# A change to a kernel

A Trainium2 kernel in Tile. Each change is traced through the code before it is run; then its result is given, and at the end why.

## The inputs

From the reference program:

~~~python
kernel_name = 'mk_adaln_ffn_d1_seqx_r4_637a3e'
_drawn_inputs = setup_inputs
def setup_inputs(seed: int=0):
    np.random.seed(seed)
    _w = jnp.asarray
    def _rec_inputs():
        import jax
        import jax.numpy as jnp
        _rk = jax.random.key(seed)
        x = -0.000125 + 0.9999 * jax.random.normal(jax.random.fold_in(_rk, 1), (32, 64, 256), jnp.float32)
        _lenS = 64 - jax.random.randint(jax.random.fold_in(_rk, 7), (32,), 0, max(1, 64 // 4) + 1, jnp.int32)
        _lenS2 = 64 - jax.random.randint(jax.random.fold_in(_rk, 8), (32,), 0, max(1, 64 // 4) + 1, jnp.int32)
        cond_1024 = jax.random.uniform(jax.random.fold_in(_rk, 11), (32, 256), jnp.float32, 0.0, 0.999927)
        return (x, cond_1024)
    x, cond_1024 = _rec_inputs()
    def _L0_cond_setup():
        import jax, jax.numpy as jnp
        import numpy as np
        DT = 0.001
        key = jax.random.key(seed)
        k1, k2 = jax.random.split(key)
        inputs = jax.random.normal(k1, (16, 512, 256), dtype=jnp.float32)
        initial_state = jax.random.uniform(k2, (16, 256), dtype=jnp.float32)
        return {'inputs': inputs, 'initial_state': initial_state}
    _L0_cond_all = _L0_cond_setup()
    _L0_cond_in = {k: v for k, v in _L0_cond_all.items() if k in ()}
    del _L0_cond_all
    def _L0_ffn_setup():
        import jax, jax.numpy as jnp
        import numpy as np
        HID, FFN, E, K = (256, 1024, 8, 2)
        CAP_FACTOR = 1.25
        key = jax.random.key(seed)
        k1, k2, k3, k4 = jax.random.split(key, 4)
        B, T = (4, 512)
        x = jax.random.normal(k1, (B, T, HID), dtype=jnp.float32)
        router_w = jax.random.normal(k2, (E, HID), dtype=jnp.float32) * 0.02
        w1 = jax.random.normal(k3, (E, HID, FFN), dtype=jnp.float32) * 0.02
        w2 = jax.random.normal(k4, (E, FFN, HID), dtype=jnp.float32) * 0.02
        return {'x': x, 'router_w': router_w, 'w1': w1, 'w2': w2}
    _L0_ffn_all = _L0_ffn_setup()
    _L0_ffn_in = {k: v for k, v in _L0_ffn_all.items() if k in ('router_w', 'w1', 'w2')}
    del _L0_ffn_all
    return {'x': x, 'cond_1024': cond_1024, 'L0_ffn_router_w': _L0_ffn_in['router_w'], 'L0_ffn_w1': _L0_ffn_in['w1'], 'L0_ffn_w2': _L0_ffn_in['w2']}
def setup_inputs(seed=0):
    import zlib
    import numpy as np
    out = dict(_drawn_inputs(seed))
    spreads = {}
    factors = {}
    for name, (base, spread) in spreads.items():
        noise = np.random.default_rng([zlib.crc32(name.encode()), seed]).standard_normal(out[name].shape)
        drawn = base * np.exp(spread * noise) if base else spread * noise
        out[name] = jnp.asarray(drawn.astype(out[name].dtype))
    for name, factor in factors.items():
        out[name] = (out[name] * factor).astype(out[name].dtype)
    return out
~~~

## The kernel

This version passes the check below. Parts that the changes do not touch are left out, as marked.

~~~python
from contextlib import ExitStack
import concourse.bass as bass
import concourse.tile as tile
from concourse import mybir
from concourse._compat import with_exitstack
from concourse.ap import dram_disjoint_views
from concourse.masks import make_identity, make_upper_triangular
F32 = mybir.dt.float32
BF16 = mybir.dt.bfloat16
I32 = mybir.dt.int32
U32 = mybir.dt.uint32
AF = mybir.ActivationFunctionType
ALU = mybir.AluOpType
AX = mybir.AxisListType
PSUM = bass.MemoryType.PSUM
DT = 0.001
INV_DT = 999.99995
TINY = 2.0**-126
CAP_FACTOR = 1.25
def tiles_at_most(N, E, K):
    return (K * N + E * 127) // 128
@with_exitstack
# ... lines 23 to 31 left out
):
    nc = tc.nc
    P = 128
    B, T, H = x.shape
    E, _, FF = w1.shape
    N = B * T
    NB = N // P
    HC = H // P
    FC = FF // P
    WE = HC * FF
    assert WE == FC * H
    of = out.rearrange("b t h -> (b t) h")
    const = ctx.enter_context(tc.tile_pool(name="const", bufs=1))
    wpool = ctx.enter_context(tc.tile_pool(name="weights", bufs=1))
    dram = ctx.enter_context(tc.tile_pool(name="dram", bufs=1, space=bass.MemoryType.DRAM))
    cond_sb = const.tile([B, H], F32, name="cond_sb")
    nc.scalar.dma_start(cond_sb, cond)
    x_sb = const.tile([P, NB, H], F32, name="x_sb")
# ... lines 50 to 52 left out
    rw_sb = const.tile([E, H], F32, name="rw_sb")
    nc.scalar.dma_start(rw_sb, router_w)
    w2_sb = wpool.tile([P, E * WE], F32, name="w2_sb")
# ... lines 56 to 65 left out
    spk_dram = dram.tile([N, H], F32, name="spk_dram")
    y_dram = dram.tile([tiles_at_most(N, E, 2) * P, H], F32, name="y_dram")
    shape = (B, T, H, E, FF)
    bad_i = const.tile([P, 1], I32, name="bad_i")
# ... lines 70 to 78 left out
SB = 32
RE = 32
@with_exitstack
def sparse(ctx, tc, xf, x_sb, cond_sb, rw_sb, w1r, w2_sb, out, bad_i, shape):
    nc = tc.nc
    P = 128
    B, T, H, E, FF = shape
    K = 2
    N = B * T
    NB = N // P
    HC = H // P
    FC = FF // P
    WE = HC * FF
    CAP = max(1, int(CAP_FACTOR * N / E * K))
    JT = NB * SB // P
    BT = NB // JT
    W = 2
    JW = JT // W
    BW = NB // W
    D = P // RE
    Q = E // D
    FAR = 4096.0
    assert E * H <= FAR
    FEW = 2.0**100
    UP = 128.0
    TOP = 512.0
    sc = ctx.enter_context(tc.tile_pool(name="sc", bufs=1))
# ... lines 106 to 110 left out
    warm = sc.tile([P, 4], F32, name="warm")
    nc.vector.memset(warm, 0.0)
    nc.scalar.activation(warm, warm, AF.Sqrt)
    zero = sc.tile([P, 1], F32, name="zero")
    nc.vector.memset(zero, 0.0)
    busy = sc.tile([P, 512], BF16, name="busy")
    nc.vector.memset(busy, 0.0)
    selc = sc.tile([3 * B, B], BF16, name="selc")
    selt = sc.tile([3 * B, B, T], BF16, name="selt")
    nc.gpsimd.memset(selc, 0.0)
    def diagonal(ap, base, value):
        nc.gpsimd.affine_select(
            out=ap,
            in_=ap,
            compare_op=ALU.not_equal,
            fill=value,
            base=base,
            pattern=[[-1, ap.shape[1]]],
            channel_multiplier=1,
        )
    def iota(out, pattern, base=0, channel_multiplier=0):
        nc.gpsimd.iota(
            out,
            pattern=pattern,
            base=base,
            channel_multiplier=channel_multiplier,
            allow_small_or_imprecise_dtypes=True,
        )
    for c in range(3):
        diagonal(selc[c * B : (c + 1) * B, :], 0, 1.0)
    trib = sc.tile([P, P], F32, name="trib")
# ... lines 142 to 147 left out
    hid = sc.tile([P, HC], I32, name="hid")
    nc.gpsimd.iota(hid, pattern=[[P, HC]], base=0, channel_multiplier=1)
    hsq = sc.tile([P, HC], I32, name="hsq")
    hlo = sc.tile([P, HC], I32, name="hlo")
    hhi = sc.tile([P, HC], I32, name="hhi")
    nc.gpsimd.tensor_tensor(hsq, hid, hid, ALU.mult)
    C = E + 2
    rwc = sc.tile([P, HC, 3, C + 2], BF16, name="rwc")
    dm = sc.tile([P, P], BF16, name="dm")
# ... lines 157 to 161 left out
    tri = sc.tile([P, P], BF16, name="tri")
    make_upper_triangular(nc, tri)
    tri_up = sc.tile([P, P], BF16, name="tri_up")
    tri_next = sc.tile([P, P], BF16, name="tri_next")
# ... lines 166 to 173 left out
    iota_s = sc.tile([P, SB, BT], BF16, name="iota_s")
    iota(iota_s, [[1, SB], [0, BT]], base=1 + int(UP))
    ident = sc.tile([P, P], F32, name="ident")
    make_identity(nc, ident)
    turn_r = sc.tile([P, SB, BT], F32, name="turn_r")
    iota(turn_r, [[1, SB], [SB, BT]])
    block_r = sc.tile([1, SB, BT], F32, name="block_r")
    iota(block_r, [[0, SB], [1, BT]])
    one = sc.tile([1, 1], F32, name="one")
# ... lines 183 to 186 left out
    bias = sc.tile([P, C], BF16, name="bias")
    nc.gpsimd.memset(bias, 0.0)
    nc.gpsimd.memset(bias[0:1, E : E + 2], FEW)
    ones = sc.tile([P, P], BF16, name="ones")
    nc.gpsimd.memset(ones, 1.0)
    turn = sc.tile([P, 2], F32, name="turn")
    trs = sc.tile([P, P], BF16, name="trs")
    top = sc.tile([P, P], BF16, name="top")
    nc.gpsimd.memset(top, 0.0)
    diagonal(top, 0, TOP)
    iota_r = sc.tile([P, RE, JW], F32, name="iota_r")
    iota(iota_r, [[1, RE], [0, JW]], base=1 + int(TOP))
    info = sc.tile([P, JT, 4], BF16, name="info")
    nc.gpsimd.memset(info[:, :, 2], 1.0)
    w1_row = sc.tile([P, Q, 2], F32, name="w1_row")
    for d in range(D):
        iota(w1_row[d * RE : (d + 1) * RE], [[D * H, Q], [int(FAR), 2]], base=d * H)
    rwt = sc.tile([P, HC, E], F32, name="rwt")
    rtmp = sc.tile([P, HC, E], F32, name="rtmp")
    def pieces(eng, out3, of, tmp):
        eng.tensor_copy(out3[0], of)
        eng.tensor_tensor(tmp, of, out3[0], ALU.subtract)
        eng.tensor_copy(out3[1], tmp)
        eng.tensor_tensor(tmp, tmp, out3[1], ALU.subtract)
        eng.tensor_copy(out3[2], tmp)
    def bc(ap, n):
        return ap.unsqueeze(2).to_broadcast([P, ap.shape[1], n])
    gp = ctx.enter_context(tc.tile_pool(name="gp", bufs=1))
    w1g = gp.tile([P, W, Q, 2, FF], F32, name="w1g")
    def clear(w, q):
        nc.scalar.copy(w1g[:, w, q, 1, :], zero[:, 0:1].to_broadcast([P, FF]))
    big = ctx.enter_context(tc.tile_pool(name="big", bufs=1))
    work = ctx.enter_context(tc.tile_pool(name="work", bufs=6))
    fw = ctx.enter_context(tc.tile_pool(name="fw", bufs=2))
    psum = ctx.enter_context(tc.tile_pool(name="psum", bufs=1, space=PSUM))
    wide = [psum.tile([P, 512], F32, name=f"wide{i}") for i in range(4)]
    mid = [psum.tile([P, 512], F32, name=f"mid{i}") for i in range(2)]
    small = [psum.tile([P, 512], F32, name=f"small{w}") for w in range(W)]
    used = {}
    def few(bank, cols):
        used[id(bank)] = used.get(id(bank), 0) + cols
        return bank[:, 512 - used[id(bank)] : 512 - used[id(bank)] + cols]
    tell = nc.tensor.matmul
    spun = [0]
    def spin(n, cols=512):
        for _ in range(n):
            spun[0] += 1
            nc.tensor.matmul(wide[spun[0] % 2][:, :cols], busy[:, :P], busy[:, :cols], start=True, stop=True)
    con = big.tile([3 * B, H], BF16, name="con")
    ctmp = big.tile([B, H], F32, name="ctmp")
    ge = big.tile([P, NB, H], BF16, name="ge")
    sums = big.tile([P, NB], BF16, name="sums")
    nb = P // T
    def state(i):
        return wide[i % 4][:, :H]
    rels = [None] * NB
    def steps(i, n=1):
        rel = work.tile([P, n, H], F32, name=f"rel{n}")
        nc.scalar.activation(rel, x_sb[:, i : i + n, :], AF.Relu, scale=DT)
        for r in range(n):
            rels[i + r] = rel[:, r, :]
    def summed_up(i):
        nc.tensor.matmul(state(i), trib, rels[i], start=True, stop=False)
    def begun(i):
        nc.tensor.matmul(
            state(i),
            selt[:, i * nb : (i + 1) * nb, :].rearrange("p b t -> p (b t)"),
            con,
            start=False,
            stop=True,
        )
    def floor(i):
        nc.vector.tensor_scalar(
            ge[:, i, :], state(i), 1.0, None, ALU.is_ge, ALU.add, accum_out=sums[:, i : i + 1]
        )
    sel = big.tile([P, JT, SB, BT], BF16, name="sel")
    nxt = big.tile([P, JT, SB, BT], BF16, name="nxt")
    seld = big.tile([P, JT, SB, BT], BF16, name="seld")
    spt = big.tile([P, JT, HC, P], BF16, name="spt")
    best = big.tile([P, JT, 8], F32, name="best")
    oh = big.tile([P, W, E, JW], BF16, name="oh")
    valid = big.tile([P, JT], BF16, name="valid")
    sq = big.tile([P, JT], F32, name="sq")
    root = big.tile([P, JT], F32, name="root")
    gap = big.tile([P, JT], F32, name="gap")
    rk_w, lg_w, tok_w = [None] * W, [None] * W, [None] * W
    NH = 3
    cum = [None] * NH
    hit = [big.tile([P, Q, D, RE, JW], BF16, name=f"hit{n}") for n in range(NH)]
    more = big.tile([P, E, JW], BF16, name="more")
    most = big.tile([P, JW], F32, name="most")
    over = big.tile([P, JW], BF16, name="over")
    far = big.tile([P, W, Q], F32, name="far")
    idx = [
        [[big.tile([P, 1], U32, name=f"idx{w}{q}{k}") for k in range(2)] for q in range(Q)] for w in range(W)
    ]
    def slots_to_rows(n, q, j):
        return hit[n][:, q, :, :, j].rearrange("p d r -> p (d r)")
    def tiles(n):
        return range(JW) if n < 2 else range(JW, JT)
    members = ((0,), (1, 2))
    def strike(n, q):
        nc.vector.tensor_tensor(
            hit[n][:, q],
            cum[n][:, q * D : (q + 1) * D, :].unsqueeze(2).to_broadcast([P, D, RE, JW]),
            iota_r.unsqueeze(1).to_broadcast([P, D, RE, JW]),
            ALU.is_equal,
        )
    def chain(w, between):
        bs, js = slice(w * BW, (w + 1) * BW), slice(w * JW, (w + 1) * JW)
# ... lines 297 to 299 left out
        live = big.tile([P, BW], BF16, name=f"live{w}")
# ... lines 301 to 307 left out
        for j in range(JW):
            t = w * JW + j
            for n, out in enumerate((sel, nxt)):
                nc.vector.tensor_tensor(
                    out[:, t],
                    rk[:, n, j, :].unsqueeze(1).to_broadcast([P, SB, BT]),
                    iota_s,
                    ALU.is_equal,
                )
            nc.vector.tensor_tensor(seld[:, t], sel[:, t], nxt[:, t], ALU.subtract)
            sp = mid[j][:, : HC * P].rearrange("p (c s q) -> p c s q", c=HC, q=BT)
            for c in range(HC):
                for q in range(BT):
                    nc.tensor.matmul(
                        sp[:, c, :, q],
                        ge[:, t * BT + q, c * P : (c + 1) * P],
                        seld[:, t, :, q],
                        start=True,
                        stop=True,
                    )
        for j in range(JW):
            copy = nc.vector.tensor_copy if j == 0 else nc.scalar.copy
            copy(spt[:, w * JW + j].rearrange("p c s -> p (c s)"), mid[j][:, : HC * P])
        between("spikes")
        ps = few(other_bank, JW * C).rearrange("p (j c) -> p j c", c=C)
        pv = few(mid[0], JW * 2).rearrange("p (j c) -> p j c", c=2)
        lg_w[w] = ps
        for j in range(JW):
            tell(ps[:, j], ones, bias, start=True, stop=False)
            for c in range(HC):
                for n in range(3):
                    k = E if n else C
                    tell(
                        ps[:, j, :k],
                        spt[:, w * JW + j, c, :],
                        rwc[:, c, n, :k],
                        start=False,
                        stop=(c, n) == (HC - 1, 2),
                    )
            for c in range(HC):
                for n in range(2):
                    tell(
                        pv[:, j, n:],
                        spt[:, w * JW + j, c, :],
# ... lines 352 to 356 left out
        s1 = pv[:, :, 0]
        nc.scalar.activation(sq[:, js], s1, AF.Square)
        for j in range(JW):
            nc.vector.max(out=best[:, w * JW + j, :], in_=ps[:, j])
        nc.vector.tensor_tensor(
            oh[:, w].rearrange("p e j -> p j e"), ps[:, :, :E], bc(best[:, js, K - 1], E), ALU.is_ge
        )
        for n in members[w]:
            src = more if n == 1 else oh[:, w]
            before = ((more, 0), (more, 1), (oh[:, 1], 0)) if w else ((oh[:, 0], 0),)
            if n == 1:
                before = before[:1]
            cum[n] = few(one_bank, E * JW).rearrange("p (e j) -> p e j", j=JW)
            flat = cum[n].rearrange("p e j -> p (e j)")
            tell(flat, trs, src.rearrange("p e j -> p (e j)"), start=True, stop=False)
            tell(flat, top, src.rearrange("p e j -> p (e j)"), start=False, stop=False)
            for i, (of, j) in enumerate(before):
                last = i == len(before) - 1
                if n == 2 and of is more:
                    tell(
                        cum[n], ones, of[:, :, j : j + 1].to_broadcast([P, E, JW]), start=False, stop=last
                    )
                else:
                    tell(cum[n][:, :, 1], ones, of[:, :, j], start=False, stop=last)
        nc.vector.tensor_tensor(root[:, js], pv[:, :, 1], sq[:, js], ALU.subtract)
        nc.scalar.activation(root[:, js], root[:, js], AF.Relu)
        nc.scalar.activation(root[:, js], root[:, js], AF.Sqrt, scale=0.25)
        between("places")
        nc.vector.tensor_scalar(info[:, js, 3], ps[:, :, E], -2.0 * FEW, None, ALU.is_le)
        strike(members[w][-1], 0)
        nc.vector.scalar_tensor_tensor(info[:, js, 0], s1, 0.5, root[:, js], ALU.mult, ALU.add)
        if w:
            strike(members[w][0], 0)
        nc.vector.tensor_tensor(info[:, js, 1], s1, info[:, js, 0], ALU.subtract)
        ri = few(mid[1], Q * 4).rearrange("p (q c) -> p q c", c=4)
        want = [(n, j) for n in members[w] for j in range(JW)]
        for q in range(Q):
            for s in (slice(0, 1), slice(1, 4)):
                for n, j in want:
                    tell(
                        ri[:, q, s],
                        slots_to_rows(n, q, j),
# ... lines 399 to 412 left out
            for k in range(2):
                nc.gpsimd.indirect_dma_start(
                    out=w1g[:, w, q, k, :],
                    out_offset=None,
                    in_=w1r,
                    in_offset=bass.IndirectOffsetOnAxis(ap=idx[w][q][k], axis=0),
                    bounds_check=E * H - 1,
                    oob_is_err=False,
                )
            between(f"rows{q}")
    place = sc.tile([P, 1], BF16, name="place")
    iota(place, [[1, 1]], channel_multiplier=1)
    blk_j = sc.tile([P, JT], F32, name="blk_j")
    iota(blk_j, [[BT, JT]])
    iota_p = sc.tile([P, P], BF16, name="iota_p")
    iota(iota_p, [[1, P]], base=1)
    iota_o = sc.tile([P, P], F32, name="iota_o")
    iota(iota_o, [[1, P]], base=1)
    own = sc.tile([P, D], F32, name="own")
# ... lines 432 to 434 left out
    what = sc.tile([P, JT, 3], BF16, name="what")
    nc.gpsimd.memset(what[:, :, 2], 1.0)
    xlim = sc.tile([P, 1], F32, name="xlim")
    nc.gpsimd.memset(xlim, -0.9 / (T * DT))
    flag = sc.tile([P, 10], BF16, name="flag")
    nc.gpsimd.memset(flag, 0.0)
    blk = sc.tile([P, JT], F32, name="blk")
    tok1 = sc.tile([P, JT], F32, name="tok1")
    spin(6)
    pieces(nc.vector, [con[c * B : (c + 1) * B, :] for c in range(3)], cond_sb, ctmp)
    for i, n in ((0, 1), (1, 1), (2, 1), (3, 1), (4, 1), (5, 1), (6, 1), (7, 1)):
        steps(i, n)
    for i in range(3):
        summed_up(i)
    for i in range(3):
        begun(i)
        floor(i)
    for i in range(3, BW):
        summed_up(i)
        begun(i)
        floor(i)
# ... lines 456 to 458 left out
        if i == 5:
            nc.vector.tensor_copy(rwc[:, :, 0, C + 1], hhi)
            nc.vector.tensor_copy(rwc[:, :, 1, C + 1], hlo)
    clear(0, 0)
    tp = few(small[1], HC * E).rearrange("p (c e) -> p c e", e=E)
    for c in range(HC):
        nc.tensor.transpose(tp[:, c, :], rw_sb[:, c * P : (c + 1) * P], ident[:E, :E])
# ... lines 466 to 468 left out
    pieces(nc.gpsimd, [rwc[:, :, c, :E] for c in range(3)], rwt, rtmp)
    def second_states(at):
        if at == "live":
            tb = few(small[1], 2)
            tell(tb[:, 0:1], turn_r[0:1].rearrange("p s q -> p (s q)"), one, start=True, stop=True)
            tell(tb[:, 1:2], block_r.rearrange("p s q -> p (s q)"), one, start=True, stop=True)
            nc.scalar.copy(turn, tb)
            clear(0, 1)
            nc.gpsimd.tensor_scalar(trs, turn_r.rearrange("p s q -> p (s q)"), turn[:, 0:1], None, ALU.is_ge)
            nc.gpsimd.tensor_scalar(blk, blk_j, turn[:, 1:2], None, ALU.add)
            nc.gpsimd.tensor_copy(what[:, :, 1], blk)
            nc.gpsimd.tensor_scalar(tok1, blk, float(P), 1.0, ALU.mult, ALU.add)
            for i in (12, 14):
                steps(i, 2)
            summed_up(8)
        if at == "ranks":
            begun(8)
            summed_up(9)
            begun(9)
        if at == "spikes":
            floor(8)
            summed_up(10)
            begun(10)
        if at == "logits":
            summed_up(11)
            begun(11)
        if at == "places":
            summed_up(12)
            begun(12)
        if at == "rows0":
            floor(9)
        if at == "rows1":
            for i in range(10, NB):
                floor(i)
                if i + 3 < NB:
                    summed_up(i + 3)
                    begun(i + 3)
    def others(at):
        if at == "live":
            nc.vector.tensor_reduce(most, cum[0].rearrange("p e j -> p j e"), AX.X, ALU.max)
            nc.vector.tensor_scalar(over, most, TOP + RE, None, ALU.is_gt)
            nc.vector.tensor_tensor(more, oh[:, 0], over.unsqueeze(1).to_broadcast([P, E, JW]), ALU.mult)
        if at in ("ranks", "spikes", "logits", "places"):
            spin(1, 256)
    chain(0, second_states)
    clear(1, 0)
    clear(1, 1)
    chain(1, others)
    nc.scalar.activation(warm, zero[:, 0:1].to_broadcast([P, 4]), AF.Exp)
    spin(8)
    for w in range(W):
        js = slice(w * JW, (w + 1) * JW)
        nc.vector.tensor_tensor(gap[:, js], best[:, js, 1], best[:, js, 0], ALU.subtract)
        nc.vector.tensor_scalar(valid[:, js], lg_w[w][:, :, E], 0.0, None, ALU.is_lt)
        tok_w[w] = few(small[w], JW)
        for j in range(JW):
            tell(
                tok_w[w][:, j : j + 1],
                sel[:, w * JW + j].rearrange("p s q -> p (s q)"),
                place,
                start=True,
                stop=True,
            )
    g0 = big.tile([P, JT], F32, name="g0")
    g1 = big.tile([P, JT], F32, name="g1")
    nc.scalar.activation(g1, gap, AF.Exp)
    nc.scalar.activation(warm, zero[:, 0:1].to_broadcast([P, 4]), AF.Gelu)
    member = [big.tile([P, JW], BF16, name="member0"), big.tile([P, JT], BF16, name="member1")]
    spot = [big.tile([P, JW], BF16, name="spot0"), big.tile([P, JT], BF16, name="spot1")]
    nc.vector.tensor_tensor(member[0], valid[:, :JW], over, ALU.subtract)
    nc.vector.tensor_copy(member[1][:, :JW], over)
    nc.vector.tensor_copy(member[1][:, JW:], valid[:, JW:])
    at = [None] * W
    for w in range(W):
        n = (w + 1) * JW
        at[w] = few(small[w], n)
        tell(at[w], tri, member[w], start=True, stop=False)
        for j in range(n - 1):
            tell(
                at[w][:, j + 1 :],
                ones,
                member[w][:, j : j + 1].to_broadcast([P, n - 1 - j]),
                start=False,
                stop=j == n - 2,
            )
    ohk = big.tile([P, K, JT, E], BF16, name="ohk")
    for w in range(W):
        js = slice(w * JW, (w + 1) * JW)
        nc.vector.tensor_tensor(ohk[:, 0, js], lg_w[w][:, :, :E], bc(best[:, js, 0], E), ALU.is_equal)
    ohj = [oh[:, w].rearrange("p e j -> p j e") for w in range(W)]
    for w in range(W):
        js = slice(w * JW, (w + 1) * JW)
        nc.vector.tensor_tensor(ohk[:, 0, js], ohk[:, 0, js], ohj[w], ALU.mult)
    for w in range(W):
        js = slice(w * JW, (w + 1) * JW)
        nc.vector.tensor_tensor(ohk[:, 1, js], ohj[w], ohk[:, 0, js], ALU.subtract)
    cc = big.tile([P, K, JT], BF16, name="cc")
    for k in range(K):
        nc.vector.tensor_tensor(cc[:, k, :], ohk[:, k, :, k], valid, ALU.subtract)
    cp = few(small[0], K * JT).rearrange("p (k j) -> p k j", k=K)
    tell(cp.rearrange("p k j -> p (k j)"), trs, cc.rearrange("p k j -> p (k j)"), start=True, stop=False)
    for j in range(JT - 1):
        tell(cp[:, :, j + 1 :], ones, bc(cc[:, :, j], JT - 1 - j), start=False, stop=j == JT - 2)
    for w in range(W):
        nc.vector.tensor_tensor(spot[w], at[w], member[w], ALU.mult)
        js = slice(w * JW, (w + 1) * JW)
        nc.vector.tensor_copy(what[:, js, 0], tok_w[w])
    nc.vector.tensor_scalar(g0, g1, 1.0, None, ALU.add)
    nc.vector.tensor_tensor(tok1, tok1, what[:, :, 0], ALU.add)
    nc.vector.reciprocal(g0, g0)
    pos = big.tile([P, K, JT], F32, name="pos")
    nc.vector.tensor_tensor(pos, cp, tok1.unsqueeze(1).to_broadcast([P, K, JT]), ALU.add)
    nc.vector.tensor_tensor(g1, g1, g0, ALU.mult)
    g = big.tile([P, K, JT, E], F32, name="g")
    gsum = big.tile([P, JT, E], F32, name="gsum")
    gpc = big.tile([P, JT, E, 3], BF16, name="gpc")
    def gated():
        for k, gk in enumerate((g0, g1)):
            nc.vector.tensor_tensor(g[:, k], ohk[:, k], bc(gk, E), ALU.mult)
        for k in range(K):
            nc.vector.scalar_tensor_tensor(
                g[:, k, :, k], pos[:, k, :], float(CAP), g[:, k, :, k], ALU.is_le, ALU.mult
            )
        nc.vector.tensor_tensor(gsum, g[:, 0], g[:, 1], ALU.add)
        pieces(nc.vector, [gpc[:, :, :, c] for c in range(3)], gsum, g[:, 0])
    gate = big.tile([P, W, Q], F32, name="gate")
    back = big.tile([P, W, Q, P], F32, name="back")
    gr_w, ro_w = [None] * W, [None] * W
    def returns(w):
        gr = few(small[w], Q * D * 3).rearrange("p (q d c) -> p q d c", d=D, c=3)
        ro = few(small[w], Q)
        gr_w[w], ro_w[w] = gr, ro
        want = [(n, j) for n in members[w] for j in range(JW)]
        for q in range(Q):
            for n, j in want:
                tell(
                    gr[:, q].rearrange("p d c -> p (d c)"),
                    slots_to_rows(n, q, j),
# ... lines 607 to 610 left out
            for n, j in want:
                t = tiles(n)[j]
                tell(
                    ro[:, q : q + 1],
                    slots_to_rows(n, q, j),
                    spot[w][:, t : t + 1],
                    start=(n, j) == want[0],
                    stop=(n, j) == want[-1],
                )
    def returned(w):
        gd = big.tile([P, Q, D], F32, name=f"gd{w}")
        nc.vector.tensor_reduce(gd, gr_w[w], AX.X, ALU.add)
        ros = big.tile([P, Q], F32, name=f"ros{w}")
        nc.vector.tensor_copy(ros, ro_w[w])
        nc.vector.tensor_tensor(gd, gd, own.unsqueeze(1).to_broadcast([P, Q, D]), ALU.mult)
        nc.vector.tensor_reduce(gate[:, w, :], gd, AX.X, ALU.add)
        for q in range(Q):
            nc.vector.tensor_scalar(
                back[:, w, q, :], iota_o, ros[:, q : q + 1], gate[:, w, q : q + 1], ALU.is_equal, ALU.mult
            )
    xg = big.tile([P, W, H], F32, name="xg")
    idx_x = [big.tile([P, 1], U32, name=f"idx_x{w}") for w in range(W)]
    idx_s = [big.tile([P, 1], U32, name=f"idx_s{w}") for w in range(W)]
    def tokens(w):
        n = (w + 1) * JW
        onto = big.tile([P, n, P], BF16, name=f"onto{w}")
        nc.vector.tensor_tensor(onto, bc(spot[w], P), iota_p.unsqueeze(1).to_broadcast([P, n, P]), ALU.is_equal)
        to_ps = few(small[w], 3)
        for j in range(n):
            tell(to_ps, onto[:, j, :], what[:, j, :], start=j == 0, stop=j == n - 1)
        return to_ps
    def tokens_x(w, to_ps):
        to = big.tile([P, 3], F32, name=f"to{w}")
        nc.vector.tensor_copy(to, to_ps)
        tk = big.tile([P, 1], F32, name=f"tk{w}")
        nc.vector.scalar_tensor_tensor(tk, to[:, 1:2], float(P), to[:, 0:1], ALU.mult, ALU.add)
        nc.vector.tensor_copy(idx_x[w], tk)
        none = big.tile([P, 1], F32, name=f"none{w}")
        nc.vector.tensor_scalar(none, to[:, 2:3], -2.0 * N, 2.0 * N, ALU.mult, ALU.add)
        nc.vector.tensor_tensor(idx_s[w], tk, none, ALU.add)
        nc.gpsimd.indirect_dma_start(
            out=xg[:, w, :],
            out_offset=None,
            in_=xf,
            in_offset=bass.IndirectOffsetOnAxis(ap=idx_x[w], axis=0),
            bounds_check=N - 1,
            oob_is_err=False,
        )
    worst = big.tile([P, 10], F32, name="worst")
    xhigh = big.tile([P, W * Q], F32, name="xhigh")
    def check(n, op, value, col, parts=P):
        nc.vector.tensor_scalar(
            flag[:parts, n : n + 1], worst[:parts, col : col + 1], value, None, op
        )
    def checks():
        nc.vector.tensor_reduce(worst[:B, 0:1], cond_sb, AX.X, ALU.max)
        nc.vector.tensor_reduce(worst[:B, 1:2], cond_sb, AX.X, ALU.min)
        check(0, ALU.is_ge, 1.0, 0, B)
        check(1, ALU.is_lt, 0.0, 1, B)
        many = big.tile([P, 8], F32, name="many")
        for w in range(W):
            nc.vector.tensor_reduce(many[:, w : w + 1], lg_w[w][:, :, E], AX.X, ALU.min)
            nc.vector.tensor_reduce(many[:, 4 + w : 5 + w], spot[w], AX.X, ALU.max)
            nc.vector.tensor_reduce(many[:, 6 + w : 7 + w], rk_w[w][:, 0], AX.XY, ALU.max)
        for n in (1, 2):
# ... lines 676 to 680 left out
        nc.vector.tensor_reduce(worst[:, 4:5], many[:, 0:2], AX.X, ALU.min)
        check(4, ALU.is_lt, -4.0 * FEW, 4)
        nc.vector.tensor_reduce(worst[:, 5:6], many[:, 2:4], AX.X, ALU.max)
        check(5, ALU.is_gt, TOP + RE, 5)
        red = big.tile([P, W, JW], F32, name="red")
        for w in range(W):
            nc.vector.tensor_reduce(red[:, w], ohj[w], AX.X, ALU.add)
        flat = red.rearrange("p w j -> p (w j)")
        nc.vector.scalar_tensor_tensor(flat, valid, -float(K), flat, ALU.mult, ALU.add)
        nc.vector.tensor_tensor(flat, flat, flat, ALU.mult)
        nc.vector.tensor_reduce(worst[:, 6:7], flat, AX.X, ALU.max)
        check(6, ALU.is_gt, 0.5, 6)
        nc.vector.tensor_reduce(worst[:, 7:8], gap, AX.X, ALU.min)
        check(7, ALU.is_lt, -60.0, 7)
    order = [(w, q) for q in range(Q) for w in range(W)]
    hs, hts, ys = {}, {}, {}
    def add_rows(u, s):
        w, q = order[u]
        g = w1g[:, w, q]
        nc.vector.tensor_tensor(g[:, 0, s], g[:, 0, s], g[:, 1, s], ALU.add)
    def hidden(u, s):
        w, q = order[u]
        if u not in hs:
            hs[u] = fw.tile([P, FF], F32, name="h")
        nc.scalar.activation(hs[u][:, s], w1g[:, w, q, 0, s], AF.Gelu, scale=INV_DT)
    def turn_rows(u, cs):
        if u not in hts:
            hts[u] = fw.tile([P, FC, P], F32, name="ht")
        for c in cs:
            nc.tensor.transpose(
                wide[c // 4][:, c % 4 * P : (c % 4 + 1) * P], hs[u][:, c * P : (c + 1) * P], ident
            )
    def turned(copy, u, cs):
        lo, hi = cs[0], cs[-1] + 1
        copy(
            hts[u][:, lo:hi, :].rearrange("p c s -> p (c s)"),
            wide[lo // 4][:, lo % 4 * P : (lo % 4 + hi - lo) * P],
        )
    def second(u, cs):
        w, q = order[u]
        ys[u] = wide[2 + u % 2][:, :H]
        for c in cs:
            for d in range(D):
                at = (q * D + d) * WE + c * H
                nc.tensor.matmul(
                    ys[u][d * RE : (d + 1) * RE, :],
                    hts[u][:, c, d * RE : (d + 1) * RE],
                    w2_sb[:, at : at + H],
                    start=(c == 0),
                    stop=(c == FC - 1),
                )
    def taken(u):
        y = fw.tile([P, H], F32, name="y")
        nc.vector.tensor_copy(y, ys[u])
        ys[u] = y
    def look(u):
        n = NB // (W * Q)
        junk = fw.tile([P, n * H], BF16, name="junk")
        nc.scalar.activation(
            junk,
            x_sb[:, u * n : (u + 1) * n, :].rearrange("p i h -> p (i h)"),
            AF.Relu,
            bias=xlim,
            accum_out=xhigh[:, u : u + 1],
        )
    views = [v.rearrange("b t h -> (b t) h") for v in dram_disjoint_views(out, W)]
    def give(u):
# ... lines 748 to 750 left out
        if q == Q - 1:
            o = fw.tile([P, H], F32, name="o")
            nc.vector.tensor_tensor(o, total, xg[:, w, :], ALU.add)
            nc.gpsimd.indirect_dma_start(
                out=views[w],
                out_offset=bass.IndirectOffsetOnAxis(ap=idx_s[w], axis=0),
                in_=o,
                in_offset=None,
                bounds_check=N - 1,
                oob_is_err=False,
            )
    def quarter(n):
        return slice(n * FF // 4, (n + 1) * FF // 4)
    def half(n):
        return slice(n * FF // 2, (n + 1) * FF // 2)
    for n in range(3):
        add_rows(0, quarter(n))
# ... lines 768 to 783 left out
        add_rows(1, half(n))
        hidden(1, half(n))
    taken(0)
    for w in range(W):
        returned(w)
    def turn_all(u):
        turn_rows(u, range(4))
        turn_rows(u, range(4, 8))
        turned(nc.vector.tensor_copy, u, range(4))
        turned(nc.scalar.copy, u, range(4, 8))
    turn_all(1)
    to_ps = [tokens(w) for w in range(W)]
    for w in range(W):
        tokens_x(w, to_ps[w])
    last = W * Q - 1
    for u in range(1, last + 1):
# ... lines 800 to 815 left out
        if u == last:
            bad_ps = few(small[0], 10)
            tell(bad_ps, ones, flag, start=True, stop=True)
        taken(u)
    give(last)
    nbad = big.tile([P, 1], F32, name="nbad")
# ... lines 822 to 824 left out
def general(ctx, tc, x_sb, cond_sb, rw_sb, w1, w2_sb, out, spk_dram, y_dram, shape):
    nc = tc.nc
    P = 128
    B, T, H, E, FF = shape
    K = 2
    N = B * T
    NB = N // P
    HC = H // P
    FC = FF // P
    WE = HC * FF
    CAP = max(1, int(CAP_FACTOR * N / E * K))
    NT = tiles_at_most(N, E, K)
    MAXT = -(-min(K * CAP, N) // P)
    GB = 4
    NG = NB // GB
    BG = GB * P // T
    of = out.rearrange("b t h -> (b t) h").rearrange("(i p) h -> p i h", p=P)
    gc = ctx.enter_context(tc.tile_pool(name="gc", bufs=1))
    w1_sb = gc.tile([P, E * WE], F32, name="w1_sb")
# ... lines 844 to 848 left out
    ident = gc.tile([P, P], F32, name="ident")
    make_identity(nc, ident)
    tri = gc.tile([P, P], F32, name="tri")
    make_upper_triangular(nc, tri)
    trib = gc.tile([P, P], F32, name="trib")
# ... lines 854 to 856 left out
    ones = gc.tile([P, P], F32, name="ones")
    nc.gpsimd.memset(ones, 1.0)
    def iota_f(name, shape, pattern, base=0, channel_multiplier=0):
        t_i = gc.tile(shape, I32, name=name + "_i")
        nc.gpsimd.iota(t_i, pattern=pattern, base=base, channel_multiplier=channel_multiplier)
        t_f = gc.tile(shape, F32, name=name)
        nc.vector.tensor_copy(t_f, t_i)
        return t_f
# ... lines 865 to 869 left out
    slot_u = gc.tile([P, K, NB], U32, name="slot_u")
    gate = gc.tile([P, K, NB], F32, name="gate")
    idx_u = gc.tile([P, NT], U32, name="idx_u")
    off_i = gc.tile([P, NT], I32, name="off_i")
    with ExitStack() as s1:
        big = s1.enter_context(tc.tile_pool(name="big", bufs=1))
        work = s1.enter_context(tc.tile_pool(name="work", bufs=2))
        ps_c = s1.enter_context(tc.tile_pool(name="ps_c", bufs=2, space=PSUM))
        ps_t = s1.enter_context(tc.tile_pool(name="ps_t", bufs=2, space=PSUM))
        ps_1 = s1.enter_context(tc.tile_pool(name="ps_1", bufs=1, space=PSUM))
        initT = big.tile([P, HC, B], F32, name="initT")
        rwT = big.tile([P, HC, E], F32, name="rwT")
        for c in range(HC):
            tp = ps_t.tile([P, 512], F32, tag="tp", name=f"tpi{c}")
            nc.tensor.transpose(tp[:, :B], cond_sb[:B, c * P : (c + 1) * P], ident[:B, :B])
            nc.vector.tensor_copy(initT[:, c, :], tp[:, :B])
            tp = ps_t.tile([P, 512], F32, tag="tp", name=f"tpr{c}")
            nc.tensor.transpose(tp[:, :E], rw_sb[:, c * P : (c + 1) * P], ident[:E, :E])
            nc.vector.tensor_copy(rwT[:, c, :], tp[:, :E])
        lg_ps = ps_1.tile([P, NB, E], F32, name="lg_ps")
        for g in range(NG):
            rates = work.tile([P, GB, H], F32, name="rates")
# ... lines 892 to 894 left out
            spk = work.tile([P, HC, GB * P], F32, name="spk")
            for c in range(HC):
                cs = ps_c.tile([P, BG, T], F32, name="cs")
                csf = cs.rearrange("p b t -> p (b t)")
                for i in range(GB):
                    nc.tensor.matmul(
                        csf[:, i * P : (i + 1) * P],
                        rates[:, i, c * P : (c + 1) * P],
                        trib,
                        start=True,
                        stop=True,
                    )
                ini = initT[:, c, g * BG : (g + 1) * BG].unsqueeze(2)
                acc = work.tile([P, BG, T + 1], F32, name="acc")
                nc.vector.tensor_copy(acc[:, :, 0:1], ini)
                nc.vector.tensor_tensor(acc[:, :, 1:], cs, ini.to_broadcast([P, BG, T]), ALU.add)
                rnd = work.tile([P, BG, T + 1], I32, name="rnd")
                nc.vector.tensor_copy(rnd, acc)
                above = work.tile([P, BG, T + 1], F32, name="above")
                nc.vector.tensor_tensor(above, rnd, acc, ALU.is_gt)
                fl = acc
                nc.vector.tensor_tensor(fl, rnd, above, ALU.subtract)
                nc.vector.tensor_tensor(
                    spk[:, c, :].rearrange("p (b t) -> p b t", t=T),
                    fl[:, :, 1:],
                    fl[:, :, :T],
                    ALU.subtract,
                )
                nc.scalar.mul(spk[:, c, :], spk[:, c, :], INV_DT)
            spt = work.tile([P, GB, H], F32, name="spt")
            for i in range(GB):
# ... lines 926 to 933 left out
                tp = ps_t.tile([P, 512], F32, tag="tp", name=f"tps{g}_{i}")
# ... lines 935 to 941 left out
            )
        def bc(ap, n):
            return ap.unsqueeze(2).to_broadcast([P, ap.shape[1], n])
        pr = big.tile([P, NB, E], F32, name="pr")
        red = big.tile([P, NB], F32, name="red")
        nc.vector.tensor_reduce(red, lg_ps, AX.X, ALU.max)
        nc.vector.tensor_tensor(pr, lg_ps, bc(red, E), ALU.subtract)
        nc.scalar.activation(pr, pr, AF.Exp)
        nc.vector.tensor_reduce(red, pr, AX.X, ALU.add)
        nc.vector.reciprocal(red, red)
        nc.vector.tensor_tensor(pr, pr, bc(red, E), ALU.mult)
        prf = pr.rearrange("p b e -> p (b e)")
        nc.vector.scalar_tensor_tensor(prf, prf, TINY, prf, ALU.is_ge, ALU.mult)
        oh = big.tile([P, K, NB, E], F32, name="oh")
        top = big.tile([P, K, NB], F32, name="top")
        tmp = big.tile([P, NB, E], F32, name="tmp")
# ... lines 958 to 971 left out
        cum_ps = ps_1.tile([P, K * NB * E], F32, name="cum_ps")
        nc.tensor.matmul(cum_ps, tri, ohf, start=True, stop=True)
        tot_ps = ps_1.tile([P, K, NB, E], F32, name="tot_ps")
# ... lines 975 to 977 left out
        tot = big.tile([P, K, NB, E], F32, name="tot")
# ... lines 979 to 981 left out
        while d < NB:
            nxt = big.tile([P, K, NB, E], F32, name=f"sums{d}")
# ... lines 984 to 987 left out
        pos = big.tile([P, K, NB, E], F32, name="pos")
# ... lines 989 to 992 left out
        place = big.tile([P, K * NB], F32, name="place")
        nc.vector.tensor_reduce(place, pos.rearrange("p k b e -> p (k b) e"), AX.X, ALU.add)
        keep = big.tile([P, K * NB], F32, name="keep")
# ... lines 996 to 999 left out
        kept = big.tile([P, K, E], F32, name="kept")
        nc.vector.tensor_scalar(kept, sums[:, :, NB - 1, :], float(CAP), None, ALU.min)
        rows = big.tile([P, E], F32, name="rows")
        nc.vector.tensor_tensor(rows, kept[:, 0, :], kept[:, 1, :], ALU.add)
        over = big.tile([P, E, MAXT], F32, name="over")
# ... lines 1005 to 1007 left out
        ntile = big.tile([P, E], F32, name="ntile")
# ... lines 1009 to 1011 left out
        while d < E:
            nxt = big.tile([P, E], F32, name=f"ends{d}")
# ... lines 1014 to 1016 left out
        base = big.tile([P, K, E], F32, name="base")
# ... lines 1018 to 1020 left out
        past = big.tile([P, NT, E], F32, name="past")
# ... lines 1022 to 1024 left out
        texp = big.tile([P, NT], F32, name="texp")
# ... lines 1026 to 1031 left out
        slot = big.tile([P, K * NB], F32, name="slot")
# ... lines 1033 to 1037 left out
        part_i = big.tile([P, K * NB], I32, name="part_i")
        nc.vector.tensor_scalar(part_i, slot_f.bitcast(I32), P - 1, None, ALU.bitwise_and)
        part = big.tile([P, K * NB], F32, name="part")
        nc.vector.tensor_copy(part, part_i)
        tl = big.tile([P, K * NB], F32, name="tl")
# ... lines 1043 to 1046 left out
        hit = big.tile([P, K * NB, NT], F32, name="hit")
# ... lines 1048 to 1050 left out
        idx_ps = ps_1.tile([P, NT], F32, name="idx_ps")
        for j in range(K * NB):
            i = j % NB
            sel = work.tile([P, P], F32, name="sel")
# ... lines 1055 to 1061 left out
    with ExitStack() as s2:
        xp = s2.enter_context(tc.tile_pool(name="xp", bufs=4))
        hp = s2.enter_context(tc.tile_pool(name="hp", bufs=2))
        yp = s2.enter_context(tc.tile_pool(name="yp", bufs=3))
        ps_x = s2.enter_context(tc.tile_pool(name="ps_x", bufs=1, space=PSUM))
        ps_h = s2.enter_context(tc.tile_pool(name="ps_h", bufs=3, space=PSUM))
        ps_ht = s2.enter_context(tc.tile_pool(name="ps_ht", bufs=2, space=PSUM))
        ps_y = s2.enter_context(tc.tile_pool(name="ps_y", bufs=2, space=PSUM))
        def first(t):
            xg = xp.tile([P, H], F32, name="xg")
# ... lines 1072 to 1084 left out
            xt_ps = ps_x.tile([P, HC, P], F32, name="xt_ps")
            for c in range(HC):
                nc.tensor.transpose(xt_ps[:, c, :], xg[:, c * P : (c + 1) * P], ident)
            xt = xp.tile([P, HC, P], F32, name="xt")
            nc.vector.tensor_copy(xt, xt_ps)
            h = hp.tile([P, FF], F32, name="h")
            for f in range(FF // 512):
                h_ps = ps_h.tile([P, 512], F32, name="h_ps")
# ... lines 1093 to 1102 left out
        def second(t, off, h):
            ht = hp.tile([P, FC, P], F32, name="ht")
            for f in range(FF // 512):
                ht_ps = ps_ht.tile([P, 4, P], F32, name="ht_ps")
# ... lines 1107 to 1110 left out
            y_ps = ps_y.tile([P, H], F32, name="y_ps")
# ... lines 1112 to 1119 left out
            y = yp.tile([P, H], F32, name="y")
# ... lines 1121 to 1129 left out
    with tc.tile_pool(name="op", bufs=4) as op:
        for i in range(NB):
            acc = x_sb[:, i, :]
            for k in range(K):
                yk = op.tile([P, H], F32, tag=f"yk{k}", name=f"yk{k}_{i}")
# ... lines 1135 to 1140 left out
                res = op.tile([P, H], F32, tag=f"res{k}", name=f"res{k}_{i}")
# ... lines 1142 to 1146 left out
_INS = ["x", "cond_1024", "L0_ffn_router_w", "L0_ffn_w1", "L0_ffn_w2"]
_OUTS = [((32, 64, 256), "float32")]
def kernel(**inputs):
# ... lines 1150 to 1156 left out
    for name in _INS:
        a = _np.ascontiguousarray(inputs[name])
        arrays[f"in_{name}_dram"] = a
        args.append(nc.dram_tensor(f"in_{name}_dram", a.shape, _mybir.dt.from_np(a.dtype), kind="ExternalInput").ap())
    for i, (shape, dtype) in enumerate(_OUTS):
        dt = _mybir.dt.from_np(_np.dtype(dtype))
        args.append(nc.dram_tensor(f"out_{i}_dram", shape, dt, kind="ExternalOutput").ap())
# ... lines 1164 to 1169 left out
~~~

## The check

Each version is built for the chip and then run in the instruction-level simulator with its race detector on. The run must end, and the outputs must be finite and agree with the reference within bounds. A version can fail by a data race, a semaphore race, a deadlock, NaN or inf, wrong values, a read of memory that it has not written, or a refusal by the build. The simulator fills memory that was never written with NaN and refuses most reads of bytes that still belong to an earlier tile. Tile gives a tile its slot at its first write; tiles of one tag take their slots in the order in which the code first writes them, while other ready work may be reordered; a deadlock over slots is found when the kernel is built.

## Change 1, to the kernel above

~~~diff
--- before.py
+++ after.py
@@ -469,19 +469,18 @@
     pieces(nc.gpsimd, [rwc[:, :, c, :E] for c in range(3)], rwt, rtmp)
     def second_states(at):
         if at == "live":
+            summed_up(8)
+        if at == "ranks":
             tb = few(small[1], 2)
             tell(tb[:, 0:1], turn_r[0:1].rearrange("p s q -> p (s q)"), one, start=True, stop=True)
             tell(tb[:, 1:2], block_r.rearrange("p s q -> p (s q)"), one, start=True, stop=True)
             nc.scalar.copy(turn, tb)
-            clear(0, 1)
             nc.gpsimd.tensor_scalar(trs, turn_r.rearrange("p s q -> p (s q)"), turn[:, 0:1], None, ALU.is_ge)
             nc.gpsimd.tensor_scalar(blk, blk_j, turn[:, 1:2], None, ALU.add)
             nc.gpsimd.tensor_copy(what[:, :, 1], blk)
             nc.gpsimd.tensor_scalar(tok1, blk, float(P), 1.0, ALU.mult, ALU.add)
             for i in (12, 14):
                 steps(i, 2)
-            summed_up(8)
-        if at == "ranks":
             begun(8)
             summed_up(9)
             begun(9)
@@ -493,6 +492,7 @@
             summed_up(11)
             begun(11)
         if at == "places":
+            clear(0, 1)
             summed_up(12)
             begun(12)
         if at == "rows0":
@@ -503,6 +503,17 @@
                 if i + 3 < NB:
                     summed_up(i + 3)
                     begun(i + 3)
+    g0 = big.tile([P, JT], F32, name="g0")
+    g1 = big.tile([P, JT], F32, name="g1")
+    ohk = big.tile([P, K, JT, E], BF16, name="ohk")
+    ohj = [oh[:, w].rearrange("p e j -> p j e") for w in range(W)]
+    def choices(w):
+        js = slice(w * JW, (w + 1) * JW)
+        nc.vector.tensor_tensor(gap[:, js], best[:, js, 1], best[:, js, 0], ALU.subtract)
+        nc.vector.tensor_scalar(valid[:, js], lg_w[w][:, :, E], 0.0, None, ALU.is_lt)
+        nc.vector.tensor_tensor(ohk[:, 0, js], lg_w[w][:, :, :E], bc(best[:, js, 0], E), ALU.is_equal)
+        nc.vector.tensor_tensor(ohk[:, 0, js], ohk[:, 0, js], ohj[w], ALU.mult)
+        nc.vector.tensor_tensor(ohk[:, 1, js], ohj[w], ohk[:, 0, js], ALU.subtract)
     def others(at):
         if at == "live":
             nc.vector.tensor_reduce(most, cum[0].rearrange("p e j -> p j e"), AX.X, ALU.max)
@@ -510,16 +521,15 @@
             nc.vector.tensor_tensor(more, oh[:, 0], over.unsqueeze(1).to_broadcast([P, E, JW]), ALU.mult)
         if at in ("ranks", "spikes", "logits", "places"):
             spin(1, 256)
+        if at == "spikes":
+            choices(0)
     chain(0, second_states)
     clear(1, 0)
     clear(1, 1)
     chain(1, others)
     nc.scalar.activation(warm, zero[:, 0:1].to_broadcast([P, 4]), AF.Exp)
-    spin(8)
+    spin(2)
     for w in range(W):
-        js = slice(w * JW, (w + 1) * JW)
-        nc.vector.tensor_tensor(gap[:, js], best[:, js, 1], best[:, js, 0], ALU.subtract)
-        nc.vector.tensor_scalar(valid[:, js], lg_w[w][:, :, E], 0.0, None, ALU.is_lt)
         tok_w[w] = few(small[w], JW)
         for j in range(JW):
             tell(
@@ -529,15 +539,22 @@
                 start=True,
                 stop=True,
             )
-    g0 = big.tile([P, JT], F32, name="g0")
-    g1 = big.tile([P, JT], F32, name="g1")
+    spin(2)
+    choices(1)
     nc.scalar.activation(g1, gap, AF.Exp)
     nc.scalar.activation(warm, zero[:, 0:1].to_broadcast([P, 4]), AF.Gelu)
+    cc = big.tile([P, K, JT], BF16, name="cc")
+    for k in range(K):
+        nc.vector.tensor_tensor(cc[:, k, :], ohk[:, k, :, k], valid, ALU.subtract)
     member = [big.tile([P, JW], BF16, name="member0"), big.tile([P, JT], BF16, name="member1")]
     spot = [big.tile([P, JW], BF16, name="spot0"), big.tile([P, JT], BF16, name="spot1")]
     nc.vector.tensor_tensor(member[0], valid[:, :JW], over, ALU.subtract)
     nc.vector.tensor_copy(member[1][:, :JW], over)
     nc.vector.tensor_copy(member[1][:, JW:], valid[:, JW:])
+    cp = few(small[0], K * JT).rearrange("p (k j) -> p k j", k=K)
+    tell(cp.rearrange("p k j -> p (k j)"), trs, cc.rearrange("p k j -> p (k j)"), start=True, stop=False)
+    for j in range(JT - 1):
+        tell(cp[:, :, j + 1 :], ones, bc(cc[:, :, j], JT - 1 - j), start=False, stop=j == JT - 2)
     at = [None] * W
     for w in range(W):
         n = (w + 1) * JW
@@ -551,38 +568,22 @@
                 start=False,
                 stop=j == n - 2,
             )
-    ohk = big.tile([P, K, JT, E], BF16, name="ohk")
-    for w in range(W):
-        js = slice(w * JW, (w + 1) * JW)
-        nc.vector.tensor_tensor(ohk[:, 0, js], lg_w[w][:, :, :E], bc(best[:, js, 0], E), ALU.is_equal)
-    ohj = [oh[:, w].rearrange("p e j -> p j e") for w in range(W)]
-    for w in range(W):
-        js = slice(w * JW, (w + 1) * JW)
-        nc.vector.tensor_tensor(ohk[:, 0, js], ohk[:, 0, js], ohj[w], ALU.mult)
-    for w in range(W):
-        js = slice(w * JW, (w + 1) * JW)
-        nc.vector.tensor_tensor(ohk[:, 1, js], ohj[w], ohk[:, 0, js], ALU.subtract)
-    cc = big.tile([P, K, JT], BF16, name="cc")
-    for k in range(K):
-        nc.vector.tensor_tensor(cc[:, k, :], ohk[:, k, :, k], valid, ALU.subtract)
-    cp = few(small[0], K * JT).rearrange("p (k j) -> p k j", k=K)
-    tell(cp.rearrange("p k j -> p (k j)"), trs, cc.rearrange("p k j -> p (k j)"), start=True, stop=False)
-    for j in range(JT - 1):
-        tell(cp[:, :, j + 1 :], ones, bc(cc[:, :, j], JT - 1 - j), start=False, stop=j == JT - 2)
-    for w in range(W):
-        nc.vector.tensor_tensor(spot[w], at[w], member[w], ALU.mult)
-        js = slice(w * JW, (w + 1) * JW)
-        nc.vector.tensor_copy(what[:, js, 0], tok_w[w])
-    nc.vector.tensor_scalar(g0, g1, 1.0, None, ALU.add)
-    nc.vector.tensor_tensor(tok1, tok1, what[:, :, 0], ALU.add)
-    nc.vector.reciprocal(g0, g0)
+    spin(4)
     pos = big.tile([P, K, JT], F32, name="pos")
     nc.vector.tensor_tensor(pos, cp, tok1.unsqueeze(1).to_broadcast([P, K, JT]), ALU.add)
-    nc.vector.tensor_tensor(g1, g1, g0, ALU.mult)
     g = big.tile([P, K, JT, E], F32, name="g")
     gsum = big.tile([P, JT, E], F32, name="gsum")
     gpc = big.tile([P, JT, E, 3], BF16, name="gpc")
     def gated():
+        for w in range(W):
+            nc.vector.tensor_tensor(spot[w], at[w], member[w], ALU.mult)
+            js = slice(w * JW, (w + 1) * JW)
+            nc.vector.tensor_copy(what[:, js, 0], tok_w[w])
+        nc.vector.tensor_scalar(g0, g1, 1.0, None, ALU.add)
+        nc.vector.tensor_tensor(tok1, tok1, what[:, :, 0], ALU.add)
+        nc.vector.reciprocal(g0, g0)
+        nc.vector.tensor_tensor(pos, cp, tok1.unsqueeze(1).to_broadcast([P, K, JT]), ALU.add)
+        nc.vector.tensor_tensor(g1, g1, g0, ALU.mult)
         for k, gk in enumerate((g0, g1)):
             nc.vector.tensor_tensor(g[:, k], ohk[:, k], bc(gk, E), ALU.mult)
         for k in range(K):
@@ -784,14 +785,14 @@
         add_rows(1, half(n))
         hidden(1, half(n))
     taken(0)
-    for w in range(W):
-        returned(w)
+    returned(0)
     def turn_all(u):
         turn_rows(u, range(4))
         turn_rows(u, range(4, 8))
         turned(nc.vector.tensor_copy, u, range(4))
         turned(nc.scalar.copy, u, range(4, 8))
     turn_all(1)
+    returned(1)
     to_ps = [tokens(w) for w in range(W)]
     for w in range(W):
         tokens_x(w, to_ps[w])
~~~

### Trace

1. Hunks in order.
 - `second_states`: `tb`, `turn`, `trs`, `blk`, `what[:, :, 1]`, `tok1` and `steps(12, 2)`, `steps(14, 2)` move from "live" to "ranks". `summed_up(8)` stays at "live". `tb` touches `small[1]`.
 - `clear(0, 1)` moves from "live" to "places"; it writes `w1g[:, 0, 1, 1, :]`.
 - `g0`, `g1`, `ohk`, `ohj` are created earlier. The new `choices(w)` holds the `gap`, `valid` and `ohk` work.
 - `others("spikes")` calls `choices(0)`. `spin(8)` becomes 2, 2 and 4 on `wide[0]` and `wide[1]`.
 - `choices(1)` follows `tok_w`. `cc` and `cp` come before `at`; `cp` and `at[0]` are both in `small[0]`.
 - `spot`, `what[:, :, 0]`, `g0`, `tok1`, `g1` and a second `pos` go into `gated()`; one `pos` stays outside.
 - `returned(1)` moves behind `turn_all(1)`.

2. Sizes. N = 2048, NB = 16, BT = 4, JT = 4, JW = 2, BW = 8, E = 8, D = 4, Q = 2, HC = 2, W = 2.

3. Is anything made by the `tb` block read before "ranks"? The printed readers of `trs` are `tell(flat, trs, ...)`, after "logits" code in `chain`, and the `cp` matmul. `blk` is read only inside the block; `tok1` and `what` are read after both chains. `rels[12]` is first read by `summed_up(12)` at "places", and `rels[13..15]` at "rows1". Part of `chain` between "live" and "ranks" is left out, so a use of `trs` there cannot be excluded by sight; `trs` is indexed by the slot order `(s q)`, which exists only once `seld` has been applied. On the printed lines every reader follows its writer.

4. Does `tb` break an accumulation in `small[1]`? Its two matmuls carry `start=True, stop=True` on their own columns from `few`. By the Trainium skill's PSUM page a starting matmul clears the written bits of the whole bank in the quadrants it writes, but not the data. Harm needs a group open in that bank. `summed_up(8)` is open then, but it lies in `wide[0]`. The logits group `ps` starts after "spikes". The rank matmuls are left out; the name "ranks" and the following `rk[:, n, j, :]` reads put the hook after them. The bits of finished groups do not matter to readers.

5. `few` hands out columns in call order. The same requests are made, thus the total per bank is the same; each caller keeps its own returned slice. The swap of `cp` (8 columns) with `at[0]` (2) in `small[0]` likewise adds nothing.

6. The state banks: 8 in `wide[0]`, 9 in 1, 10 in 2, 11 in 3, 12 in 0. `floor(8)` at "spikes" reads `wide[0]` before `summed_up(12)` starts it. At "rows1": `floor(10)`, `summed_up(13)` into `wide[1]`, emptied by `floor(9)` at "rows0"; the last trip that starts one is i = 12, with 15 into `wide[3]`, emptied by `floor(11)`. Spins run only in `others` and later, after `floor(15)`. No spin falls into an open state group.

7. `clear(0, 1)` at "places": the gathers into `w1g[:, 0, q, k, :]` come after `between("places")` in `chain`. An out-of-range index leaves its row, so the zeros must be there first, and they are: the clear is traced before the DMA, and the overlap in `w1g` makes the DMA wait. `zero` is memset at the start. The bytes are cleared in time.

8. `choices(0)` in chain 1 at "spikes". It reads `best[:, 0:2, 0]`, `best[:, 0:2, 1]`, `lg_w[0]` and `oh[:, 0]`, all written in `chain(0)`. Chain 1 writes `best[:, 2:4]` and `oh[:, 1]`, so nothing replaces them. `gap`, `valid` and `ohk` are written for columns 0:2 only. `ohj[1]` is merely a view when made. The VectorE read of `lg_w[0]` may share a bank with TensorE writes of chain 1; Tile serialises two engines within one PSUM tile. Each instruction has one PSUM tensor at most: `lg_w[w]` against `bc(best...)` in SBUF.

9. `choices(1)` comes after `chain(1)`, so columns 2:4 are complete before `Exp` reads all of `gap`, before `cc` reads all of `ohk` and `valid`, and before `member`. The order within `ohk` is unchanged per w: equality, product, difference. `over` comes from `others("live")`, ahead of `member[0]`.

10. `cp` before `at`: can the two groups in `small[0]` interleave? `cp` has one starting matmul over all 8 columns, then j = 0, 1, 2 adding to the tails, with `stop` at j = 2. `at[0]` then starts its own columns, one further matmul at j = 0. `cc` precedes `member` on VectorE, so `cp` is ready first and is traced first; its later matmuls need only `cc` and `ones`. The old code had the two groups back to back in the other order. TensorE matmuls complete in program order by the skill's TensorE page. Nothing separates a `cp` start from its tail.

11. `pos` is computed twice. The outer one uses `tok1` before the token part is added: finite, since `tok1` was filled at "ranks" and `cp` is complete. Does that stale value survive? In `gated()`, `tok1` gets `what[:, :, 0]` added, then `pos` is rewritten whole before the `is_le` against CAP reads it. `cp` is only read, so the second sum is right; it is a dead first write, not an error. `tok1` is added to once provided `gated` is called once.

12. Are `spot` and `what[:, :, 0]` read before `gated()` runs? `returns` reads `spot`, `tokens` reads both, `checks` reads `spot`. The calls to `gated` and `returns` are in left-out lines after the first `add_rows`. `returns` multiplies `slots_to_rows` into 12 columns `(d c)` with c = 3, the shape of `gpc`, which only `gated` writes; so `gated` must come first for the passing version already. `tokens` is called after `taken(0)`. The place of the `checks` call is not printed. Names: in `gated`, `at`, `member`, `cp` and `tok_w` are free names of `sparse`; `w` and `js` are local; the integer `at` in `second` is local there.

13. `returned(1)` after `turn_all(1)`: it reads `gr_w[1]`, `ro_w[1]` and `own`, and writes `gate[:, 1]` and `back[:, 1]`. `turn_all(1)` touches `wide[0]`, `wide[1]` and `hts[1]` only. The users of `back` sit in the loop from u = 1 on or in `give`, after both. `tokens` opens new columns of `small[w]` after the read in code order. The two blocks commute.

14. Weighing. No printed reader has been put ahead of its writer, no PSUM group is split, and space does not grow. The riskiest new access is the later `spot` and `what` write in `gated()`; the `gpc` need of `returns` and the late `tokens` call close it, with the unseen `checks` call as residue. The next is `trs` at "ranks", closed by its first printed use in `cum`. The forecast is that the version passes.

Verdict before the run: it passes the check (chance of passing: 88 in 100).

### Result

The version passed the check.

## Why change 1 passed

A near version read memory that it had not written, or went out of bounds:

~~~text
RuntimeError: Attempt to read data for sbuf tensor g0_344 (id: 91) accessed memory that's uninitialized
~~~

From that version to this one:

~~~diff
--- before.py
+++ after.py
@@ -493,4 +493,5 @@
             begun(11)
         if at == "places":
+            clear(0, 1)
             summed_up(12)
             begun(12)
@@ -524,5 +525,4 @@
             choices(0)
     chain(0, second_states)
-    clear(0, 1)
     clear(1, 0)
     clear(1, 1)
@@ -572,5 +572,4 @@
     pos = big.tile([P, K, JT], F32, name="pos")
     nc.vector.tensor_tensor(pos, cp, tok1.unsqueeze(1).to_broadcast([P, K, JT]), ALU.add)
-    nc.vector.tensor_tensor(g1, g1, g0, ALU.mult)
     g = big.tile([P, K, JT, E], F32, name="g")
     gsum = big.tile([P, JT, E], F32, name="gsum")
~~~

The easiest place to break was the gate arithmetic moved into `gated()`. The gate tile `g0` is first written by `nc.vector.tensor_scalar(g0, g1, 1.0, None, ALU.add)`, which now stands only there. Next come `nc.vector.reciprocal(g0, g0)`, then `nc.vector.tensor_tensor(g1, g1, g0, ALU.mult)`, then the loop that reads both. Before that, `g1` already holds `Exp` of `gap`, so each read has a writer traced ahead of it.

The near version also kept the product outside, after the outer `pos`. There nothing had written `g0`: creating the tile with `big.tile` writes no bytes. The message names `g0_344` as uninitialized, and that product is the only differing line that reads `g0`. The rule comes from the message and from the check as stated: unwritten memory must as a rule not be read. The outer `pos` stays harmless, because its inputs are written and `gated()` rewrites it whole.

The other difference is `clear(0, 1)`, which the near version placed after `chain(0, second_states)`, whose gathers fill `w1g[:, w, q, k, :]`. Zeroing the k = 1 half of w = 0, q = 1 afterwards would likely wipe rows already gathered (not run separately). At "places" the clear precedes those gathers.

On a chip. No chip run of this version is shown, and a pass in the simulator leaves that open.

The trace in hindsight. Step 12, with 11, decided the forecast by placing readers after `gated()`. Neither follows `g0` from its first write to the product, the spot where the near version broke; step 1 merely lists it.

Step 6: "Spins run only in `others` and later" is false: `spin(6)` runs before the first `summed_up`. Step 13: "touches `wide[0]`, `wide[1]` and `hts[1]` only" is false: `turn_rows` also reads `hs[1]` and `ident`. Step 9 is too wide in saying that `cc` reads all of `ohk`: it reads only `ohk[:, k, :, k]`. None of these changes the outcome.

Steps 3 and 4 on the rank code, 12 on the call sites of `gated`, `returns` and `checks`, and 13 on the users of `back` rested on left-out lines. The pass settles in the simulator that no read there met unwritten bytes.

To carry over. When a chain of writes moves into a helper that runs later, check that every line left at the old place reads only tiles already written there, and that a clear of a gather's target still precedes the gather.
